# A change to a kernel

A Trainium2 kernel in Tile for eight cores. Each change is traced through the code before it is run; then its result is given, and at the end why.

## The inputs

From the reference program:

~~~python
kernel_name = 'mk_seq_preln_d1_jaxref_r8_c0f5d7'
_drawn_inputs = setup_float32
def setup_float32(seed: int=0):
    np.random.seed(seed)
    _w = jnp.asarray
    def _L0_attn_setup():
        import jax, jax.numpy as jnp
        import numpy as np
        EPS = 1e-08
        def log_g(x):
            return jnp.where(x >= 0, jnp.log(jax.nn.relu(x) + 0.5 + EPS), -jax.nn.softplus(-x) + EPS)
        key = jax.random.key(0)
        k_x, k_w = jax.random.split(key)
        B, S, D, H = (8, 512, 128, 128)
        x_t = jax.random.normal(k_x, (B, S, D), dtype=jnp.float32)
        std = np.sqrt(2.0 / (5.0 * (3 * H)))
        W = jax.random.normal(k_w, (3 * H, D), dtype=jnp.float32) * std
        return {'x_t': x_t, 'W': W}
    _L0_attn_in = _L0_attn_setup()
    def _L0_ffn_setup():
        import jax, jax.numpy as jnp
        import numpy as np
        B, S, D, E, F = (2, 256, 128, 8, 512)
        key = jax.random.key(0)
        k1, k2, k3, k4 = jax.random.split(key, 4)
        x = jax.random.normal(k1, (B, S, D), dtype=jnp.float32)
        gate_w = jax.random.normal(k2, (E, D), dtype=jnp.float32) * 0.02
        w1 = jax.random.normal(k3, (E, D, F), dtype=jnp.float32) * 0.02
        w2 = jax.random.normal(k4, (E, F, D), dtype=jnp.float32) * 0.02
        return {'x': x, 'gate_w': gate_w, 'w1': w1, 'w2': w2}
    _L0_ffn_in = _L0_ffn_setup()
    _d = {'L0_attn_x_t': _L0_attn_in['x_t'], 'L0_attn_W': _L0_attn_in['W'], 'L0_ffn_gate_w': _L0_ffn_in['gate_w'], 'L0_ffn_w1': _L0_ffn_in['w1'], 'L0_ffn_w2': _L0_ffn_in['w2']}
    _x0 = _d['L0_attn_x_t']
    _d['L0_attn_x_t'] = jax.random.normal(jax.random.fold_in(jax.random.key(0), 1), (16, 256, 128), dtype=_x0.dtype)
    del _x0
    return _d
def setup_float32(seed=0):
    import zlib
    import numpy as np
    out = dict(_drawn_inputs(seed))
    spreads = {}
    factors = {}
    for name, (base, spread) in spreads.items():
        noise = np.random.default_rng([zlib.crc32(name.encode()), seed]).standard_normal(out[name].shape)
        drawn = base * np.exp(spread * noise) if base else spread * noise
        out[name] = jnp.asarray(drawn.astype(out[name].dtype))
    for name, factor in factors.items():
        out[name] = (out[name] * factor).astype(out[name].dtype)
    return out
def setup_inputs():
    return {k: jnp.asarray(v).astype(jnp.bfloat16) for k, v in setup_float32(0).items()}
~~~

## The kernel

This version passes the check below.

~~~python
import concourse.bass as bass
from concourse import mybir
from concourse.libnrt import PhysicalAddress
from concourse.replica_groups import get_dma_mask_from_physical, logical_to_physical_core_id
AF = mybir.ActivationFunctionType
OP = mybir.AluOpType
AX = mybir.AxisListType
BF = mybir.dt.bfloat16
F16 = mybir.dt.float16
F32 = mybir.dt.float32
U32 = mybir.dt.uint32
I32 = mybir.dt.int32
ET = mybir.EngineType
B, S, D, E, F = 16, 256, 128, 8, 512
T = 4
C = 64
NS = E * C
NX = D + E + 1
LN_EPS = 1e-05
EPS = 1e-08
def mask_to_root(arm, r):
    base = arm.logical - arm.logical % 8
    node = arm.node_id_4
    return get_dma_mask_from_physical(logical_to_physical_core_id(base + r, node), logical_to_physical_core_id(base, node))
def input_shard_spec():
    return {"L0_attn_x_t": (("core_a", "core_b", "hbm"), None, None)}
def kernel(tc, ins, outs):
    nc = tc.nc
    out = outs[0]
    x_in = ins["L0_attn_x_t"]
    w_in = ins["L0_attn_W"]
    gw_in = ins["L0_ffn_gate_w"]
    w1_in = ins["L0_ffn_w1"]
    w2_in = ins["L0_ffn_w2"]
    with (
        tc.sbuf_pool(name="const", bufs=1) as cp,
        tc.sbuf_pool(name="work", bufs=4) as wp,
        tc.tile_pool(name="psa", bufs=3, space=bass.MemoryType.PSUM) as psa,
        tc.tile_pool(name="psb", bufs=2, space=bass.MemoryType.PSUM) as psb,
        tc.tile_pool(name="psr", bufs=1, space=bass.MemoryType.PSUM) as psr,
        tc.tile_pool(name="psx", bufs=2, space=bass.MemoryType.PSUM) as psx,
    ):
        x = cp.tile([128, 2, 2, D], BF, name="x")
        w = cp.tile([128, 3, D], BF, name="w")
        gw = cp.tile([E, D], BF, name="gw")
        xv = x_in[:, :, :].rearrange("b (p j) d -> b p j d", j=2)
        nc.sync.dma_start(out=x[:, 0], in_=xv[0])
        nc.scalar.dma_start(out=x[:, 1], in_=xv[1])
        nc.sync.dma_start(out=w[:], in_=w_in[:, :].rearrange("(c p) d -> p c d", p=128))
        nc.scalar.dma_start(out=gw[:], in_=gw_in[:, :])
        w1 = cp.tile([128, E, F], BF, name="w1")
        w2 = cp.tile([128, E, 4, D], BF, name="w2")
        for e in range(0, E, 4):
            nc.sync.dma_start(out=w1[:, e : e + 4], in_=w1_in[e : e + 4, :, :].rearrange("e d f -> d e f"))
            nc.sync.dma_start(out=w2[:, e : e + 4], in_=w2_in[e : e + 4, :, :].rearrange("e (p c) d -> p e c d", c=4))
        eps = cp.tile([128, 1], F32, name="eps")
        mhalf = cp.tile([128, 1], F32, name="mhalf")
        onesb = cp.tile([128, 128], BF, name="onesb")
        ident = cp.tile([128, 128], BF, name="ident")
        identh = cp.tile([128, 128], F16, name="identh")
        aug = cp.tile([128, 2, NX], F32, name="aug")
        tri = cp.tile([128, 128], BF, name="tri")
        iota8 = cp.tile([128, 2, E], F32, name="iota8")
        base = cp.tile([1, 2, E], BF, name="base")
        iotas = cp.tile([128, NS], F16, name="iotas")
        iotap = cp.tile([128, 4], F32, name="iotap")
        every = [cp.tile([128, 8, 2, D], BF, name=f"every{b}") for b in range(2)]
        nc.vector.memset(onesb[:], 1.0)
        nc.vector.memset(eps[:], LN_EPS)
        nc.vector.memset(mhalf[:], -0.5)
        for i in range(2):
            nc.vector.memset(aug[:, i, D + E : NX], (-1.0 if i == 0 else 1.0) / D)
        nc.gpsimd.affine_select(out=ident[:], in_=onesb[:], compare_op=OP.is_equal, fill=0.0, base=0,
                                pattern=[[-1, 128]], channel_multiplier=1)
        nc.gpsimd.affine_select(out=tri[:], in_=onesb[:], compare_op=OP.is_gt, fill=0.0, base=0,
                                pattern=[[1, 128]], channel_multiplier=-1)
        nc.gpsimd.iota(iota8[:], pattern=[[0, 2], [1, E]], base=0, channel_multiplier=0, allow_small_or_imprecise_dtypes=True)
        nc.gpsimd.iota(base[:], pattern=[[0, 2], [C, E]], base=0, channel_multiplier=0, allow_small_or_imprecise_dtypes=True)
        nc.gpsimd.iota(iotas[:], pattern=[[1, NS]], base=0, channel_multiplier=0, allow_small_or_imprecise_dtypes=True)
        nc.gpsimd.iota(iotap[:], pattern=[[2 * C, 4]], base=0, channel_multiplier=1, allow_small_or_imprecise_dtypes=True)
        for b in range(2):
            nc.gpsimd.memset(every[b][:].bitcast(F32), 0.0)
        nc.gpsimd.tensor_copy(aug[:, 0, 0:D], ident[:])
        nc.gpsimd.tensor_copy(identh[:], ident[:])
        wT = cp.tile([128, 3, 128], BF, name="wT")
        st = cp.tile([128, 4, 6], F32, name="st")
        mv = cp.tile([128, 4, 2], F32, name="mv")
        sd = cp.tile([128, 4], F32, name="sd")
        rs = cp.tile([128, 4], F32, name="rs")
        xn = cp.tile([128, 4, D], BF, name="xn")
        xnT = [cp.tile([128, S], BF, name=f"xnT{b}") for b in range(2)]
        sp = [cp.tile([128, 2, S], F32, name=f"sp{b}") for b in range(2)]
        dd = [cp.tile([128, S], F32, name=f"d{b}") for b in range(2)]
        gsum = cp.tile([E, 1], F32, name="gsum")
        gm = cp.tile([E, 1], F32, name="gm")
        gwc = cp.tile([E, D], F32, name="gwc")
        xr = cp.tile([128, 4, 128], F32, name="xr")
        fg = [cp.tile([128, S], F32, name=f"fg{b}") for b in range(2)]
        sh = [cp.tile([128, S], F32, name=f"sh{b}") for b in range(2)]
        gg = [cp.tile([128, S], F32, name=f"gg{b}") for b in range(2)]
        v = [cp.tile([128, S], F32, name=f"v{b}") for b in range(2)]
        hT = [cp.tile([128, S], F32, name=f"hT{b}") for b in range(2)]
        res = [cp.tile([128, 2, D], BF, name=f"res{b}") for b in range(2)]
        m8 = [cp.tile([128, 2, 8], F32, name=f"m8{b}") for b in range(2)]
        i8 = [cp.tile([128, 2, 8], U32, name=f"i8{b}") for b in range(2)]
        mask = [cp.tile([128, 2, E], BF, name=f"mask{b}") for b in range(2)]
        prod = [cp.tile([128, 2, E], F32, name=f"prod{b}") for b in range(2)]
        slot = [cp.tile([128, 2], F32, name=f"slot{b}") for b in range(2)]
        slot16 = [cp.tile([128, 2], F16, name=f"slot16{b}") for b in range(2)]
        nm = [cp.tile([128, 2], F32, name=f"nm{b}") for b in range(2)]
        st2 = [[cp.tile([128, 6], F32, name=f"st2{b}{j}") for j in range(2)] for b in range(2)]
        va = [[cp.tile([128, 2], F32, name=f"va{b}{j}") for j in range(2)] for b in range(2)]
        vs = [[cp.tile([128, 1], F32, name=f"vs{b}{j}") for j in range(2)] for b in range(2)]
        rs2 = [[cp.tile([128, 1], F32, name=f"rs2{b}{j}") for j in range(2)] for b in range(2)]
        xc = [cp.tile([128, 2, D], BF, name=f"xc{b}") for b in range(2)]
        P = [cp.tile([128, 2, NS], BF, name=f"P{b}") for b in range(2)]
        xs = [[cp.tile([128, NS // n], BF, name=f"xs{b}{i}") for i in range(n)] for b, n in ((0, 2), (1, 1))]
        srow = [cp.tile([128, S], F16, name=f"srow{b}") for b in range(2)]
        PT = [[cp.tile([128, S], BF, name=f"PT{b}{q}") for q in range(4)] for b in range(2)]
        warm = cp.tile([128, 1], F32, name="warm")
        def stats(b):
            for j in range(2):
                nc.vector.bn_stats(st[:, 2 * b + j], x[:, b, j])
        def spread(b):
            for j in range(2):
                nc.vector.bn_aggr(mv[:, 2 * b + j], st[:, 2 * b + j])
            bs = slice(2 * b, 2 * b + 2)
            nc.scalar.activation(sd[:, bs], mv[:, bs, 1], AF.Sqrt, bias=eps[:])
        def inverse(b):
            bs = slice(2 * b, 2 * b + 2)
            nc.vector.reciprocal(rs[:, bs], sd[:, bs])
        def normed(b, j, eng, pn):
            t = 2 * b + j
            eng.tensor_scalar(xn[:, t], x[:, b, j], mv[:, t, 0:1], rs[:, t : t + 1], op0=OP.subtract, op1=OP.mult)
            nc.tensor.transpose(pn[:, j], xn[:, t], ident[:])
        def gates(b, pn):
            nc.vector.tensor_copy(xnT[b][:].rearrange("d (p j) -> d j p", j=2), pn[:])
            g = psa.tile([128, 2, S], F32, tag="pa", name="gfi")
            for c in range(2):
                nc.tensor.matmul(g[:, c], lhsT=wT[:, c], rhs=xnT[b][:], start=True, stop=True)
            nc.scalar.activation(sp[b][:], g[:], AF.Softplus, scale=-1.0)
        def drive(b, gh):
            nc.vector.scalar_tensor_tensor(gg[b][:], gh[b][:], 0.5 + EPS, sh[b][:], op0=OP.add, op1=OP.max)
        def weigh(b, eng):
            eng.scalar_tensor_tensor(v[b][:], fg[b][:], 1.0, gg[b][:], op0=OP.subtract, op1=OP.mult)
        def scan(b):
            nc.vector.tensor_tensor_scan(hT[b][:], fg[b][:], v[b][:], 0.0, op0=OP.mult, op1=OP.add)
        def add_state(b):
            for j in range(2):
                hj = hT[b][:].rearrange("d (p j) -> d j p", j=2)[:, j]
                nc.tensor.matmul(x1[b][:, j], lhsT=hj, rhs=aug[:, 1], start=False, stop=j == 1)
        def peak(b):
            for j in range(2):
                nc.vector.max(m8[b][:, j], x1[b][:, j, D : D + E])
        def moments(b, j):
            nc.vector.bn_stats(st2[b][j][:], x1[b][:, j, 0:D])
        def choose(b):
            for j in range(2):
                nc.vector.max_index(i8[b][:, j], m8[b][:, j], x1[b][:, j, D : D + E])
        def variance(b, j):
            nc.vector.bn_aggr(va[b][j][:], st2[b][j][:])
        def rstd(b, j):
            nc.vector.tensor_scalar(vs[b][j][:], va[b][j][:, 1:2], LN_EPS, None, op0=OP.add)
            nc.gpsimd.tensor_tensor(rs2[b][j][:], vs[b][j][:], mhalf[:], op=OP.pow)
        def onehot(b):
            nc.vector.tensor_tensor(mask[b][:], iota8[:], i8[b][:, :, 0:1].to_broadcast([128, 2, E]), op=OP.is_equal)
        t = {}
        def rank(b):
            rk = t["rk", b] = psr.tile([128, 2, E], F32, tag="pr", name="rk")
            nc.tensor.matmul(rk[:], lhsT=onesb[0:1, :], rhs=base[:], start=True, stop=False)
            nc.tensor.matmul(rk[:, 0], lhsT=tri[:], rhs=mask[b][:, 0], start=False, stop=False)
            nc.tensor.matmul(rk[:, 1], lhsT=onesb[:], rhs=mask[b][:, 0], start=False, stop=False)
            nc.tensor.matmul(rk[:, 1], lhsT=tri[:], rhs=mask[b][:, 1], start=False, stop=True)
        def centre(b):
            nc.scalar.copy(nm[b][:], x1[b][:, :, D + E])
            for j in range(2):
                nc.scalar.activation(xc[b][:, j], x1[b][:, j, 0:D], AF.Identity, bias=nm[b][:, j : j + 1])
        def pick(b):
            nc.vector.tensor_tensor(prod[b][:], mask[b][:], t["rk", b][:], op=OP.mult)
        def place(b):
            nc.vector.tensor_reduce(slot[b][:], prod[b][:], axis=AX.X, op=OP.add)
        def place16(b):
            nc.vector.tensor_copy(slot16[b][:], slot[b][:])
        def spread_slots(b):
            psl = t["psl", b] = psr.tile([128, 2, 128], F32, tag="pr", name="psl")
            for j in range(2):
                nc.tensor.matmul(psl[:, j], lhsT=slot16[b][:, j : j + 1].to_broadcast([128, 128]), rhs=identh[:], start=True, stop=True)
        def slotrow(b):
            nc.scalar.copy(srow[b][:], t["psl", b][:].rearrange("p t q -> p (t q)"))
        def sortmat(b, j):
            nc.vector.tensor_scalar(P[b][:, j], iotas[:], slot[b][:, j : j + 1], rs2[b][j][:], op0=OP.is_equal, op1=OP.mult)
        def gather(b, j):
            k = len(xs[b])
            n = NS // k
            for i in range(k):
                if j == 0:
                    t["xs", b, i] = psa.tile([128, n], F32, tag="pa", name="pxs")
            for i in range(k):
                nc.tensor.matmul(t["xs", b, i][:], lhsT=xc[b][:, j], rhs=P[b][:, j, i * n : (i + 1) * n], start=j == 0, stop=j == 1)
        def sorted_rows(b, i, eng):
            if eng is nc.scalar:
                eng.copy(xs[b][i][:], t["xs", b, i][:])
            else:
                eng.tensor_copy(xs[b][i][:], t["xs", b, i][:])
        def unsortmat(b, q):
            nc.vector.tensor_scalar(PT[b][q][:], srow[b][:], iotap[:, q : q + 1], None, op0=OP.is_equal)
        def up(b, q):
            h = t["h", b, q] = psa.tile([128, 2, 4, C], F32, tag="pa", name="h")
            for k in range(2):
                e = 2 * q + k
                n = E // len(xs[b])
                for c in range(4):
                    nc.tensor.matmul(h[:, k, c], lhsT=w1[:, e, c::4], rhs=xs[b][e // n][:, (e % n) * C : (e % n + 1) * C],
                                     start=True, stop=True)
        def act(b, q):
            g = t["g", b, q] = wp.tile([128, 2, 4, C], BF, name="g")
            nc.scalar.activation(g[:], t["h", b, q][:], AF.Gelu)
        def down(b, q):
            o = t["o", b, q] = psb.tile([128, D], F32, tag="pb", name="o")
            for c in range(4):
                for k in range(2):
                    nc.tensor.matmul(o[k * C : (k + 1) * C], lhsT=t["g", b, q][:, k, c], rhs=w2[:, 2 * q + k, c], start=c == 0, stop=c == 3)
        def outb(b, q):
            ob = t["ob", b, q] = wp.tile([128, D], BF, name="ob")
            nc.vector.tensor_copy(ob[:], t["o", b, q][:])
        def back(b, q):
            for j in range(2):
                nc.tensor.matmul(x1[b][:, j, 0:D], lhsT=PT[b][q][:, j * 128 : (j + 1) * 128], rhs=t["ob", b, q][:],
                                 start=False, stop=q == 3 and j == 1, skip_group_check=True)
        def result(b, eng):
            if eng is nc.scalar:
                eng.copy(res[b][:], x1[b][:, :, 0:D])
            else:
                eng.tensor_copy(res[b][:], x1[b][:, :, 0:D])
        def busy(n, pool=psb, tag="pb"):
            pb = pool.tile([128, 512], F32, tag=tag, name="busy")
            for _ in range(n):
                nc.tensor.matmul(pb[:], lhsT=ident[:], rhs=x[:].rearrange("p b j d -> p (b j d)"), start=True, stop=True)
        with tc.manual_schedule(engines={ET.PE, ET.Activation, ET.DVE}):
            pxr = psx.tile([128, 4, 128], BF, tag="px", name="pxr")
            for b in range(2):
                for j in range(2):
                    nc.tensor.transpose(pxr[:, 2 * b + j], x[:, b, j], ident[:])
            pw = psr.tile([128, 3, 128], BF, tag="pr", name="pw")
            for c in range(3):
                nc.tensor.transpose(pw[:, c], w[:, c], ident[:])
            pn = [psb.tile([128, 2, 128], BF, tag="pb", name="pn") for b in range(2)]
            stats(0)
            spread(0)
            stats(1)
            nc.scalar.copy(xr[:], pxr[:])
            inverse(0)
            spread(1)
            nc.scalar.copy(wT[:], pw[:])
            normed(0, 0, nc.vector, pn[0])
            normed(0, 1, nc.vector, pn[0])
            inverse(1)
            normed(1, 0, nc.vector, pn[1])
            normed(1, 1, nc.vector, pn[1])
            gates(0, pn[0])
            gates(1, pn[1])
            nc.vector.tensor_reduce(gsum[:], gw[:], axis=AX.X, op=OP.add)
            nc.vector.tensor_scalar(gm[:], gsum[:], 1.0 / D, None, op0=OP.mult)
            nc.vector.tensor_scalar(gwc[:], gw[:], gm[:], None, op0=OP.subtract)
            gh = [psb.tile([128, S], F32, tag="pb", name="gh") for b in range(2)]
            for b in range(2):
                nc.tensor.matmul(gh[b][:], lhsT=wT[:, 2], rhs=xnT[b][:], start=True, stop=True)
            pg = psr.tile([128, E], F32, tag="pr", name="pg")
            nc.tensor.transpose(pg[:], gwc[:], aug[0:E, 0, 0:E])
            busy(1, psa, "pa")
            nc.vector.tensor_copy(aug[:, 0, D : D + E], pg[:])
            nc.vector.tensor_scalar(aug[:, 1, 0 : D + E], aug[:, 0, 0 : D + E], -1.0, None, op0=OP.mult)
            for b in range(2):
                nc.vector.tensor_tensor(dd[b][:], sp[b][:, 0], sp[b][:, 1], op=OP.subtract)
            x1 = []
            for b in range(2):
                xl = psx.tile([128, 2, NX], F32, tag="px", name="x1")
                for j in range(2):
                    nc.tensor.matmul(xl[:, j], lhsT=xr[:, 2 * b + j], rhs=aug[:, 0], start=j == 0, stop=False)
                x1.append(xl)
            for b in range(2):
                nc.scalar.activation(sh[b][:], gh[b][:], AF.Sigmoid)
            for b in range(2):
                nc.scalar.activation(fg[b][:], dd[b][:], AF.Sigmoid, scale=-1.0)
            nc.scalar.activation(warm[:], eps[:], AF.Gelu)
            drive(0, gh)
            drive(1, gh)
            weigh(0, nc.vector)
            weigh(1, nc.vector)
            scan(0)
            scan(1)
            busy(2, psa, "pa")
            add_state(0)
            add_state(1)
            plan = [
                (19.90, peak, 0), (20.06, moments, 0, 0), (20.26, choose, 0), (20.41, variance, 0, 0), (20.49, moments, 0, 1),
                (20.68, onehot, 0), (20.77, rstd, 0, 0), (20.84, variance, 0, 1), (20.91, peak, 1), (21.06, rstd, 0, 1),
                (21.13, moments, 1, 0), (21.33, choose, 1), (21.48, pick, 0), (21.56, onehot, 1), (21.70, place, 0),
                (21.78, moments, 1, 1), (21.98, sortmat, 0, 0), (22.30, sortmat, 0, 1), (22.63, place16, 0),
                (22.70, variance, 1, 0), (22.78, variance, 1, 1), (22.85, pick, 1), (22.94, rstd, 1, 0), (23.00, rstd, 1, 1),
                (23.08, place, 1), (23.28, place16, 1), (23.70, sortmat, 1, 0), (24.02, unsortmat, 0, 0), (24.20, sortmat, 1, 1),
                (24.53, unsortmat, 0, 1), (24.73, unsortmat, 0, 2), (24.92, unsortmat, 0, 3), (25.16, sorted_rows, 1, 0, nc.vector),
                (25.83, outb, 0, 0), (26.10, outb, 0, 1), (26.30, unsortmat, 1, 0), (26.50, unsortmat, 1, 1), (26.70, unsortmat, 1, 2),
                (26.90, unsortmat, 1, 3), (27.40, outb, 0, 2), (27.70, outb, 0, 3), (28.60, result, 0, nc.vector),
                (28.95, outb, 1, 0), (29.20, outb, 1, 1), (29.60, outb, 1, 2), (29.80, outb, 1, 3), (30.50, result, 1, nc.scalar),
                (20.80, centre, 0), (22.10, centre, 1), (23.10, sorted_rows, 0, 0, nc.scalar), (23.37, sorted_rows, 0, 1, nc.scalar),
                (23.64, slotrow, 0), (24.00, act, 0, 0), (24.48, act, 0, 1), (24.96, act, 0, 2), (25.45, act, 0, 3),
                (25.93, slotrow, 1), (26.47, act, 1, 0), (26.95, act, 1, 1), (28.07, act, 1, 2), (28.55, act, 1, 3),
                (19.95, busy, 1), (20.97, rank, 0), (21.30, busy, 2), (21.85, rank, 1), (22.40, gather, 0, 0), (22.78, gather, 0, 1),
                (23.04, spread_slots, 0), (23.17, busy, 1), (23.50, up, 0, 0), (23.77, up, 0, 1), (24.03, up, 0, 2), (24.30, spread_slots, 1),
                (24.43, gather, 1, 0), (24.70, gather, 1, 1), (25.00, up, 0, 3), (25.37, down, 0, 0), (25.63, down, 0, 1),
                (26.00, up, 1, 0), (26.30, back, 0, 0), (26.43, up, 1, 1), (26.70, back, 0, 1), (26.94, down, 0, 2), (27.20, down, 0, 3),
                (27.60, up, 1, 2), (27.87, up, 1, 3), (28.10, back, 0, 2), (28.25, back, 0, 3), (28.50, down, 1, 0), (28.75, down, 1, 1),
                (29.03, down, 1, 2), (29.30, down, 1, 3), (29.70, back, 1, 0), (29.80, back, 1, 1), (29.90, back, 1, 2), (30.10, back, 1, 3),
            ]
            for _, stage, *args in sorted(plan, key=lambda p: p[0]):
                stage(*args)
        with tc.collective(replica_groups=[list(range(8))], shared_outs=[every[0][:], every[1][:]], sems=2) as cc:
            sems = cc.sems
            for arm in tc.SwitchCoreId([ET.Pool], n=256):
                me = arm.logical % 8
                if me == 0:
                    total = 0
                    for r in range(1, 8):
                        total += bin(mask_to_root(arm, r)).count("1")
                    cc.wait_entry_barrier(synchronizes=[every[0][:], every[1][:]])
                    for b in range(2):
                        cc.wait_inc(sems[b], total, acquire=[every[b][:]])
                else:
                    root = PhysicalAddress.from_phys(logical_to_physical_core_id(arm.logical - me, arm.node_id_4), node_id=arm.node_id_4)
                    for b in range(2):
                        cc.remote_dma(every[b][:, me], res[b][:], remote_sem=sems[b], pid=root.pnc, routing_id=root.rid,
                                      dma_engine_mask=mask_to_root(arm, me))
        ov = out[:, :, :].rearrange("(r b) (p j) d -> b p r j d", r=8, j=2)
        for b in range(2):
            eng = nc.sync if b == 0 else nc.scalar
            eng.dma_start(out=ov[b][:, 0], in_=res[b][:])
            eng.dma_start(out=ov[b][:, 1:4], in_=every[b][:, 1:4])
            eng.dma_start(out=ov[b][:, 4:8], in_=every[b][:, 4:8])
~~~

## The check

Each version is built for the chip and then run in the instruction-level simulator with its race detector on. The run must end, and the outputs must be finite and agree with the reference within bounds. A version can fail by a data race, a semaphore race, a deadlock, NaN or inf, wrong values, a read of memory that it has not written, or a refusal by the build. The simulator fills memory that was never written with NaN and refuses most reads of bytes that still belong to an earlier tile. Tile gives a tile its slot at its first write; tiles of one tag take their slots in the order in which the code first writes them, while other ready work may be reordered; a deadlock over slots is found when the kernel is built.

## Change 1, to the kernel above

~~~diff
--- before.py
+++ after.py
@@ -117,6 +117,7 @@
         xs = [[cp.tile([128, NS // n], BF, name=f"xs{b}{i}") for i in range(n)] for b, n in ((0, 2), (1, 1))]
         srow = [cp.tile([128, S], F16, name=f"srow{b}") for b in range(2)]
         PT = [[cp.tile([128, S], BF, name=f"PT{b}{q}") for q in range(4)] for b in range(2)]
+        most = cp.tile([1, 1], I32, name="most")
         warm = cp.tile([128, 1], F32, name="warm")
         def stats(b):
             for j in range(2):
@@ -232,6 +233,44 @@
                 eng.copy(res[b][:], x1[b][:, :, 0:D])
             else:
                 eng.tensor_copy(res[b][:], x1[b][:, :, 0:D])
+        def census():
+            pc = t["pc"] = psr.tile([1, 2, E], F32, tag="pr", name="pc")
+            for b in range(2):
+                for j in range(2):
+                    nc.tensor.matmul(pc[:, b], lhsT=onesb[:, 0:1], rhs=mask[b][:, j], start=b + j == 0, stop=b + j == 2)
+        def largest():
+            nc.vector.tensor_reduce(most[:], t["pc"][:].rearrange("p b e -> p (b e)"), axis=AX.X, op=OP.max)
+        def every_expert():
+            xa = cp.tile([128, 4, D], BF, name="xa")
+            xaT = cp.tile([128, 4, 128], BF, name="xaT")
+            mf = cp.tile([128, 4, E], F32, name="mf")
+            acc = cp.tile([128, 4, D], F32, name="acc")
+            for b in range(2):
+                for j in range(2):
+                    u = 2 * b + j
+                    nc.tensor.matmul(x1[b][:, j], lhsT=xr[:, u], rhs=aug[:, 0], start=j == 0, stop=False)
+                add_state(b)
+                nc.vector.tensor_copy(acc[:, 2 * b : 2 * b + 2], x1[b][:, :, 0:D])
+                nc.vector.tensor_copy(mf[:, 2 * b : 2 * b + 2], mask[b][:])
+                for j in range(2):
+                    u = 2 * b + j
+                    nc.vector.tensor_scalar(xa[:, u], xc[b][:, j], rs2[b][j][:], None, op0=OP.mult)
+                    pa = psb.tile([128, 128], BF, tag="pb", name="pa")
+                    nc.tensor.transpose(pa[:], xa[:, u], ident[:])
+                    nc.vector.tensor_copy(xaT[:, u], pa[:])
+            for e in range(E):
+                ga = wp.tile([128, 4, 4, 128], BF, name="ga")
+                for c in range(4):
+                    ha = psa.tile([128, 4, 128], F32, tag="pa", name="ha")
+                    nc.tensor.matmul(ha[:], lhsT=w1[:, e, c::4], rhs=xaT[:], start=True, stop=True)
+                    nc.scalar.activation(ga[:, c], ha[:], AF.Gelu)
+                for u in range(4):
+                    oa = psb.tile([128, D], F32, tag="pb", name="oa")
+                    for c in range(4):
+                        nc.tensor.matmul(oa[:], lhsT=ga[:, c, u], rhs=w2[:, e, c], start=c == 0, stop=c == 3)
+                    nc.vector.scalar_tensor_tensor(acc[:, u], oa[:], mf[:, u, e : e + 1], acc[:, u], op0=OP.mult, op1=OP.add)
+            for b in range(2):
+                nc.vector.tensor_copy(x1[b][:, :, 0:D], acc[:, 2 * b : 2 * b + 2])
         def busy(n, pool=psb, tag="pb"):
             pb = pool.tile([128, 512], F32, tag=tag, name="busy")
             for _ in range(n):
@@ -301,13 +340,13 @@
                 (23.08, place, 1), (23.28, place16, 1), (23.70, sortmat, 1, 0), (24.02, unsortmat, 0, 0), (24.20, sortmat, 1, 1),
                 (24.53, unsortmat, 0, 1), (24.73, unsortmat, 0, 2), (24.92, unsortmat, 0, 3), (25.16, sorted_rows, 1, 0, nc.vector),
                 (25.83, outb, 0, 0), (26.10, outb, 0, 1), (26.30, unsortmat, 1, 0), (26.50, unsortmat, 1, 1), (26.70, unsortmat, 1, 2),
-                (26.90, unsortmat, 1, 3), (27.40, outb, 0, 2), (27.70, outb, 0, 3), (28.60, result, 0, nc.vector),
-                (28.95, outb, 1, 0), (29.20, outb, 1, 1), (29.60, outb, 1, 2), (29.80, outb, 1, 3), (30.50, result, 1, nc.scalar),
+                (26.90, unsortmat, 1, 3), (27.40, outb, 0, 2), (27.70, outb, 0, 3), (25.75, largest),
+                (28.95, outb, 1, 0), (29.20, outb, 1, 1), (29.60, outb, 1, 2), (29.80, outb, 1, 3),
                 (20.80, centre, 0), (22.10, centre, 1), (23.10, sorted_rows, 0, 0, nc.scalar), (23.37, sorted_rows, 0, 1, nc.scalar),
                 (23.64, slotrow, 0), (24.00, act, 0, 0), (24.48, act, 0, 1), (24.96, act, 0, 2), (25.45, act, 0, 3),
                 (25.93, slotrow, 1), (26.47, act, 1, 0), (26.95, act, 1, 1), (28.07, act, 1, 2), (28.55, act, 1, 3),
                 (19.95, busy, 1), (20.97, rank, 0), (21.30, busy, 2), (21.85, rank, 1), (22.40, gather, 0, 0), (22.78, gather, 0, 1),
-                (23.04, spread_slots, 0), (23.17, busy, 1), (23.50, up, 0, 0), (23.77, up, 0, 1), (24.03, up, 0, 2), (24.30, spread_slots, 1),
+                (23.04, spread_slots, 0), (23.17, busy, 1), (23.50, up, 0, 0), (23.77, up, 0, 1), (24.03, up, 0, 2), (24.30, spread_slots, 1), (24.55, census),
                 (24.43, gather, 1, 0), (24.70, gather, 1, 1), (25.00, up, 0, 3), (25.37, down, 0, 0), (25.63, down, 0, 1),
                 (26.00, up, 1, 0), (26.30, back, 0, 0), (26.43, up, 1, 1), (26.70, back, 0, 1), (26.94, down, 0, 2), (27.20, down, 0, 3),
                 (27.60, up, 1, 2), (27.87, up, 1, 3), (28.10, back, 0, 2), (28.25, back, 0, 3), (28.50, down, 1, 0), (28.75, down, 1, 1),
@@ -315,6 +354,11 @@
             ]
             for _, stage, *args in sorted(plan, key=lambda p: p[0]):
                 stage(*args)
+            n = nc.values_load(most[0:1, 0:1], engines=[ET.PE, ET.Activation, ET.DVE], min_val=0, max_val=S)
+            with tc.If(n > C, preferred_fallthrough_block=False):
+                every_expert()
+            result(0, nc.vector)
+            result(1, nc.scalar)
         with tc.collective(replica_groups=[list(range(8))], shared_outs=[every[0][:], every[1][:]], sems=2) as cc:
             sems = cc.sems
             for arm in tc.SwitchCoreId([ET.Pool], n=256):
~~~

### Trace

1. Hunks, in order.
 - `most`, a [1,1] int32 constant tile.
 - `census`: a new tile `pc` [1,2,E] F32 of tag "pr" in `psr`, with four matmuls from `onesb` and `mask`.
 - `largest`: a DVE max-reduce of `pc` into `most`.
 - `every_expert`: a dense recomputation with new tiles `xa`, `xaT`, `mf`, `acc`, `ga` (pool `wp`), `ha` (tag "pa"), `pa` and `oa` (tag "pb"), writing `x1`.
 - Plan: both `result` entries go, `(25.75, largest)` and `(24.55, census)` come.
 - After the plan: `values_load`, `tc.If(n > C ...)`, then both `result` calls.

2. `most`. It is written by `tensor_reduce(most[:], ...)` from an F32 PSUM source with 16 elements on one partition, maximum 256. Integers of that size are exact in fp32. The output lies in SBUF, so the 4-byte PSUM write rule does not arise. The one writer comes before the `values_load` in the code.

3. `census` arithmetic. Flags: (b,j)=(0,0) has start; (0,1), (1,0) and (1,1) do not; `stop` is at b+j==2, the last. Does the start on `pc[:, 0]` leave `pc[:, 1]` holding stale data? The Trainium skill's page on PSUM says the first matmul clears the written-bits over the whole 2 KiB bank in its quadrants, so (1,0) overwrites and (1,1) adds. M is 1, `pc` has one partition, and the counts come out right. `mask[1]` is written by `onehot` at 21.56, before 24.55.

4. The slot of `pc`. The pool is `tc.tile_pool(name="psr", bufs=1, ...)`: one slot for tag "pr". Its tiles in code order are:
 - `pw`: read by the `wT` copy;
 - `pg`: read by the `aug` copy;
 - `rk` of 0: written 20.97, read by `pick` 0 at 21.48;
 - `rk` of 1: written 21.85, read by `pick` 1 at 22.85;
 - `psl` of 0: written 23.04, read by `slotrow` 0 at 23.64;
 - `psl` of 1: written 24.30, read by `slotrow` 1 at 25.93;
 - `pc`: written 24.55, read by `largest` at 25.75.
 Up to `psl` of 1, every tile's reader sorts before the next tile's first write. The last pair breaks this: `pc` is first written at 24.55 while the reader of `psl` 1 stands at 25.93. Can the slot still come free in time?

5. Follow the engines. The plan runs inside `tc.manual_schedule(engines={ET.PE, ET.Activation, ET.DVE})`, and the sorted times give the order on each.
 - PE from 24.30: `spread_slots` 1 (24.30), `gather` 1,0 (24.43), `census` (24.55), `gather` 1,1 (24.70), `up` 0,3 (25.00), `down` 0,0 (25.37).
 - Activation from 24.00: `act` 0,0 (24.00), `act` 0,1 (24.48), `act` 0,2 (24.96), `act` 0,3 (25.45), `slotrow` 1 (25.93).
 The first `census` matmul needs the one "pr" slot, so it waits for `nc.scalar.copy(srow[b][:], t["psl", b]...)` with b=1. That copy stands behind `act` 0,3 on Activation. `act` 0,3 reads `t["h", 0, 3]`, written only by `up` 0,3. `up` 0,3 stands on PE behind `census`.

6. The cycle is therefore `census` → `slotrow` 1 → `act` 0,3 → `up` 0,3 → `census`. Could an earlier entry of Activation be the only obstacle? `act` 0,0 to 0,2 depend on `up` at 23.50, 23.77 and 24.03, all ahead of `census`, so Activation gets as far as `act` 0,3 and stops there.

7. Could an ordering escape exist? `slotrow` 1 itself depends only on `psl` 1, so a free scheduler could put it ahead of `act` 0,3. The manual schedule names Activation and PE, and the plan's whole purpose is to fix their order. Giving `pc` the slot before `psl` 1 does not help either: tiles of one tag are first written in code order, and `psl` 1 comes first. No second slot exists, since bufs=1. The cycle does not depend on data or on timing.

8. DVE side: `largest` at 25.75 waits for `census`, as would all later DVE work. It adds another waiter without being needed for the cycle.

9. `every_expert`, briefly. `w1[:, e, c::4]` takes f = 4p+c, matching `w2` with rows `(p c)`. `ha` is 4·128·4 = 2048 bytes, one bank. The lhsT `ga[:, c, u]` is [128,128], and `oa` has tokens on its partitions. Its `mf` scalar is F32 [128,1]. `xaT` takes u = 2b+j in turn, all four written before the loop over e. PSUM stays at 3+2+1+2 = 8 banks since only existing tags are used.

10. `x1` in the branch: the rebuild starts with `start=j == 0`, which clears the bank's bits, then j=1 lands in other columns of the same bank and `add_state` adds. `acc` then takes the state with the dense experts added, and `x1` is rewritten for `result`. Nothing wrong shows here.

11. `values_load` and the moved `result`: `result` 0 and 1 read `x1` after the `back` stages and after the `If`, and the two DMA paths and `remote_dma` still read `res` afterwards. How the build places a branch inside a manual schedule is not in the printed lines, and nothing rests on it.

12. Weighing. The one certain fault is the slot cycle of steps 4 to 6, met while the schedule is being built, before any simulated value exists. The forecast is a deadlock over the single "pr" slot, found at build time; the residual doubt is whether the Activation order could be relaxed.

Verdict before the run: it deadlocks (chance of passing: 5 in 100).

### Result

The version deadlocked.

~~~text
concourse.bass_interp.DeadlockException: Deadlock detected!
Tile pc_423 (needed by I-424, InstMatmult from kernel.py::240) is waiting for a slot of tag 'pr' of pool 'psr' (bufs=1); all of that tag's slots are held by psl_415.
If the tiles on a line above must be live at the same time, raise bufs= for their tag or give some of them another tag.
Core 0, ins I-425, InstMatmult from kernel.py::240 deadlocked waiting for instruction I-424, InstMatmult from kernel.py::240 to start in instruction I-425
Core 0, ins I-426, InstMatmult from kernel.py::240 deadlocked waiting for instruction I-425, InstMatmult from kernel.py::240 to start in instruction I-426
Core 0, ins I-428, InstMatmult from kernel.py::200 deadlocked waiting for instruction I-427, InstMatmult from kernel.py::240 to start in instruction I-428
Core 0, ins I-434, InstMatmult from kernel.py::214 deadlocked waiting for instruction I-428, InstMatmult from kernel.py::200 to start in instruction I-434
Core 0, ins I-435, InstMatmult from kernel.py::214 deadlocked waiting for instruction I-434, InstMatmult from kernel.py::214 to start in instruction I-435
Core 0, ins I-436, InstMatmult from kernel.py::214 deadlocked waiting for instruction I-434, InstMatmult from kernel.py::214 to start in instruction I-436
Core 0, ins I-437, InstMatmult from kernel.py::214 deadlocked waiting for instruction I-436, InstMatmult from kernels/tile_own_4
~~~

## Trying a fix

Steps 4 to 6 found it. `pc_423` is the `census` tile, `psl_415` is `psl` of 1, and I-424 to I-427 are the matmuls of line 240. I-428 (line 200, `gather` 1,1) and I-434 (line 214, `up` 0,3) queue behind them. The message is cut.

~~~diff
--- before.py
+++ after.py
@@ -341,5 +341,5 @@
                 (24.53, unsortmat, 0, 1), (24.73, unsortmat, 0, 2), (24.92, unsortmat, 0, 3), (25.16, sorted_rows, 1, 0, nc.vector),
                 (25.83, outb, 0, 0), (26.10, outb, 0, 1), (26.30, unsortmat, 1, 0), (26.50, unsortmat, 1, 1), (26.70, unsortmat, 1, 2),
-                (26.90, unsortmat, 1, 3), (27.40, outb, 0, 2), (27.70, outb, 0, 3), (25.75, largest),
+                (26.90, unsortmat, 1, 3), (27.40, outb, 0, 2), (27.70, outb, 0, 3), (27.05, largest),
                 (28.95, outb, 1, 0), (29.20, outb, 1, 1), (29.60, outb, 1, 2), (29.80, outb, 1, 3),
                 (20.80, centre, 0), (22.10, centre, 1), (23.10, sorted_rows, 0, 0, nc.scalar), (23.37, sorted_rows, 0, 1, nc.scalar),
@@ -347,5 +347,5 @@
                 (25.93, slotrow, 1), (26.47, act, 1, 0), (26.95, act, 1, 1), (28.07, act, 1, 2), (28.55, act, 1, 3),
                 (19.95, busy, 1), (20.97, rank, 0), (21.30, busy, 2), (21.85, rank, 1), (22.40, gather, 0, 0), (22.78, gather, 0, 1),
-                (23.04, spread_slots, 0), (23.17, busy, 1), (23.50, up, 0, 0), (23.77, up, 0, 1), (24.03, up, 0, 2), (24.30, spread_slots, 1), (24.55, census),
+                (23.04, spread_slots, 0), (23.17, busy, 1), (23.50, up, 0, 0), (23.77, up, 0, 1), (24.03, up, 0, 2), (24.30, spread_slots, 1), (26.20, census),
                 (24.43, gather, 1, 0), (24.70, gather, 1, 1), (25.00, up, 0, 3), (25.37, down, 0, 0), (25.63, down, 0, 1),
                 (26.00, up, 1, 0), (26.30, back, 0, 0), (26.43, up, 1, 1), (26.70, back, 0, 1), (26.94, down, 0, 2), (27.20, down, 0, 3),
~~~

At 26.20 `census` follows `up` 0,3 on PE, so `act` 0,3 and then `slotrow` 1 can finish and free the "pr" slot. `largest` at 27.05 still follows `census`, and no later tile wants that slot. PSUM stays at 8 banks. The remaining risk is what the deadlock hid: `values_load`, the `If` inside the manual schedule, and tiles first written in its arm. The arm uses only the three engines that load `n`, so a pass is likelier than not. Chance of passing: 77 in 100.

The patched version passed the check.

The run confirms that a place for `census` after `up` 0,3 and the move of `largest` behind it end the deadlock, and that the build takes the `If` after the plan, inside the manual schedule. The patch cures the fault and drops no part of the change. It gives up the early count: `census` and `largest` now stand at 26.20 and 27.05. Whether `every_expert` ran is not shown, and the patched version was not run on a chip.

## Why change 1 failed

The rule is that a tag's slot frees only after its holder's last access, here its last reader, so with bufs=1 and fixed engine orders nothing which that access waits for may stand behind the next tile's first write. It comes from the single buffer of `psr` and the engine orders fixed under `tc.manual_schedule`. Before the change `psl` 1 was the last "pr" tile, so no first write waited for its reader.

On a chip. The build stops while the instructions are being ordered, so no program exists and nothing reaches a chip.

The trace in hindsight. No correction of the deciding steps is needed: steps 4 to 6 hold, and their sort times recount correctly. Step 12's residual doubt whether the Activation order could be relaxed is settled, since the build did stop. Step 11 left open how the build places a branch inside the manual schedule and rested nothing on it; the patched version keeps that `tc.If` and passes, so it builds. The pass does not prove the values of `every_expert`. No second fault showed.

To carry over. When a new tile joins a tag whose slots are all held in a hand-ordered plan, find the last accesses of the holders, reads and writes. For each, follow what it waits for: its inputs, the slot and the earlier users of its output, the work ahead of it on its engine, and what that work waits for in turn. If every such chain returns to the new tile's first write or to work queued behind it, no slot frees; with bufs=1 there is one holder to follow.
